# A change to a kernel

A Trainium2 kernel in raw Bass. Each change is traced through the code before it is run; then its result is given, and at the end why.

## The inputs

From the reference program:

~~~python
kernel_name = 'mk_gps_d2_gnn_r8_309ef2'
~~~

The reference program's inputs, by name, type and shape:

~~~text
x: float32 [1250, 1024]
src: int32 [20000]
dst: int32 [20000]
edge_type_2: int32 [20000]
L0_gnn_W: float32 [1024, 1024]
L0_gnn_b: float32 [1024]
L0_mix_W_qkv: float32 [1024, 3072]
L0_mix_gamma: float32 [1024]
L0_mix_beta: float32 [1024]
L0_mix_W_out: float32 [1024, 1024]
L0_mix_b_out: float32 [1024]
L0_ffn_w_gate: int32 [384, 1024]
L0_ffn_w_up: int32 [384, 1024]
L0_ffn_w_down: int32 [1024, 384]
L1_gnn_ln_weight: float32 [1024]
L1_gnn_W_rel: float32 [2, 1024, 286]
L1_gnn_W_root: float32 [1024, 286]
L1_gnn_conv_bias: float32 [286]
L1_gnn_wo_weight: float32 [286, 1024]
L1_mix_w_qkv: float32 [3072, 1024]
L1_mix_w_out: float32 [1024, 1024]
L1_mix_b_out: float32 [1024]
L1_ffn_Wg: float32 [1024, 8]
L1_ffn_W1: float32 [8, 1024, 256]
L1_ffn_b1: float32 [8, 256]
L1_ffn_W2: float32 [8, 256, 1024]
L1_ffn_b2: float32 [8, 1024]
~~~

## The kernel

This version passes the check below. Parts that the changes do not touch are left out, as marked.

~~~python
from contextlib import ExitStack
import numpy as np
import concourse.bass as bass
from concourse import mybir
F32 = mybir.dt.float32
F16 = mybir.dt.float16
I16 = mybir.dt.int16
I32 = mybir.dt.int32
U32 = mybir.dt.uint32
ALU = mybir.AluOpType
ACT = mybir.ActivationFunctionType
AX = mybir.AxisListType
NODES, DIM, EDGES = 1250, 1024, 20000
TN, NT = 128, 10
NP = TN * NT
LAST = NODES - TN * (NT - 1)
KD = DIM // 128
HEADS, DH = 16, 64
PAIRS = HEADS // 2
CH = ((0, 512), (512, 512), (1024, NODES - 1024))
HID = 384
FF, FFP = 286, 288
YOFF = (0, 128, FFP - 128)
NREL = 2
NE, HE = 8, 256
SS, BS = 2.0**8, 2.0**4
MT, MC = (2 * NODES + NE + NE * 127) // 128, 28
BLOCK = (3, 4, 5, 6, 0, 1, 2, 7)
PIECE, PIECES = 512, NE * 4096 // 512
# ... lines 30 to 36 left out
XS, WS, QS, VS, OS0 = 2.0**10, 2.0**8, 2.0**3, 2.0**6, 2.0**6
PS = QS * QS * DH**0.5
OS1, GS, AS, HS, YS = 2.0**4, 2.0**6, 2.0**6, 2.0**4, 2.0**4
SLOTS = [("mix0_qkv", 3 * PAIRS // 2), ("gnn0", 4), ("mix0_out", 4), ("ffn_up", 3), ("ffn_down", 1),
         ("gnn1", 3), ("gnn1_out", 1), ("mix1_qkv", PAIRS), ("mix1_out", 4)]
ATT = 6 + 6 * NT
TILES = [("mix0", PAIRS * ATT + PAIRS // 2 * NT), ("gnn0", 4 * NT), ("mix0_out", 4 * NT), ("agg0", 2 * NT), ("ffn_up", 18),
# ... lines 44 to 46 left out
TURNS = [("ln0", NT), ("lnO", NT), ("agg0", 2 * NT), ("ln1", NT), ("ln2", NT), ("gnn1", NT), ("tO", NT), ("ln3", NT)]
def firsts(table):
    at, out = 0, {}
# ... lines 50 to 53 left out
SLOT0, TILE0, TURN0 = firsts(SLOTS), firsts(TILES), firsts(TURNS)
# ... lines 55 to 58 left out
        self.eng, self.sem, self.base, self.local, self.reg, self.per = eng, sem, 0, 0, None, 0
# ... lines 60 to 62 left out
    def link(self, ins):
        ins.then_inc(self.sem, 1)
        self.local += 1
        self.eng.wait_ge(self.sem, self.value())
# ... lines 67 to 74 left out
def build_program(nc, A, out):
    with ExitStack() as ctx:
# ... lines 77 to 92 left out
        def sem(name):
            return ctx.enter_context(nc.semaphore(name))
        SCR, S1 = 40960, 10240
# ... lines 96 to 101 left out
        R0, R2, R1 = part(0, SCR + 10240), part(SCR + 10240, 40960), part(SCR + 51200, 40960)
        WR = region("WR", 12288 + 4 * 6144)
        SR = region("SR", S1 + 29000)
# ... lines 105 to 109 left out
        wst, wsti = WR(0, F32, 3072), WR(0, I32, 3072)
        wh = [WR(12288 + 12288 * s, F16, 3072) for s in range(2)]
        wl = [WR(12288 + 12288 * s + 6144, F16, 3072) for s in range(2)]
# ... lines 113 to 155 left out
        Hl = [SR(S1 + 5760, F16, NT, FFP, parts=TN), R0(SCR, F16, NT, FFP, parts=TN)]
# ... lines 157 to 161 left out
        yTh, yTl = R2(12032, F16, 3, NP), R2(19712, F16, 3, NP)
        cbias = R2(30720, F32, FF, parts=TN)
        qf = [SR(S1 + 5120 * s, F32, NP) for s in range(2)]
# ... lines 165 to 173 stand in the diff
        gs = [SR(S1 + 20480 + 320 * j, F32, NT, NE, parts=TN) for j in range(8)]
        g1 = [SR(S1 + 23040 + 40 * j, F32, NT, parts=TN) for j in range(4)]
        wg_f = SR(S1 + 23200, F32, KD, NE)
        wg_h, wg_l = SR(S1 + 23456, F16, KD, NE), SR(S1 + 23584, F16, KD, NE)
        b2s, b1s = SR(S1 + 23712, F16, DIM), SR(S1 + 25760, F16, HE)
        hT = [SR(S1 + 26272 + 1024 * s, F16, 2, 2, 128) for s in range(2)]
        ident_h = SR(S1 + 28320, F16, 128)
        cf = SR(S1 + 28576, F32, 86)
        node_id, node_ok, node_far = cf[:, 0:10], cf[:, 10:20], cf[:, 20:40]
        row_q, row_e, block_step, iota_tf, gid = cf[:, 40:41], cf[:, 41:42], cf[:, 42:50], cf[:, 50:78], cf[:, 78:86]
        c16 = SR(4096, F16, 432)
        iota_q, before, ones_h, iota_t, ids_h = (c16[:, 0:128], c16[:, 128:256], c16[:, 256:384], c16[:, 384:412],
                                                 c16[:, 412:432])
# ... lines 187 to 196 left out
        til, upto, first_t, first_s = (SR(1840 + 32 * j, F32, NE) for j in range(4))
# ... lines 198 to 200 left out
        tile_e, tile_b = SR(2272, F32, MC, NE), SR(3168, F32, MC, NE)
        blk_f, exp_f, spare_q, id_f = (SR(5120 + 112 * j, F32, MC) for j in range(4))
        blk_i, idx = SR(5568, I32, MC), SR(5680, U32, MC)
# ... lines 204 to 210 stand in the diff
        hr = [WR(34816 + 1024 * j, F16, 2, HE) for j in range(2)]
        WB = RB(2048, F16, NE, 8192)
        ident = sb("ident", [128, 128], F32)
# ... lines 214 to 220 left out
        units = sb("units", [128, 4], F32)
# ... lines 222 to 232 left out
        ps = ctx.enter_context(nc.psum_tensor("ps", [128, 4, 512], F32))
        pt = ctx.enter_context(nc.psum_tensor("pt", [128, 2, 2, 512], F32))
        pth = [pt[:, s, :, :].rearrange("p b c -> p (b c)").bitcast(F16).rearrange("p (b k n) -> p b k n", b=2, k=KD)
# ... lines 236 to 241 left out
        rows_d = nc.dram_tensor("rows_split", (NP, 2 * DIM), F16, kind="Internal").ap()
        moe_d = nc.dram_tensor("moe_split", (NE, 128, 8192), F16, kind="Internal").ap()
# ... lines 244 to 249 left out
        mm_done = sem("mm_done")
        evac = sem("evac")
# ... lines 252 to 260 left out
        turn_done = sem("turn_done")
# ... lines 262 to 300 left out
        pw_loaded = [sem("pw_loaded0"), sem("pw_loaded1")]
        pw_split, pw_saved = sem("pw_split"), [sem("pw_saved0"), sem("pw_saved1")]
        xr_hi, xr_ready, xr_saved = sem("xr_hi"), sem("xr_ready"), [sem("xr_saved0"), sem("xr_saved1")]
        sel_ready, pos_done, free_ready, fill_done = (sem("sel_ready"), sem("pos_done"), sem("free_ready"),
                                                      sem("fill_done"))
# ... lines 306 to 312 stand in the diff
        y_made, y_out = sem("y_made"), [sem("y_out0"), sem("y_out1")]
        summed = [sem("summed0"), sem("summed1")]
        stored = sem("stored")
        block = ctx.enter_context(nc.Block())
        def load(eng, n, dst, src):
            if not isinstance(n, int) or n > 0:
                eng.wait_ge(w_split, n)
            eng.dma_start(dst, src).then_inc(w_loaded, 16)
        def rows_of(i):
            return TN if i < NT - 1 else LAST
        def one(ap):
            return ap.rearrange("a p n -> p (a n)")
# ... lines 325 to 352 left out
        def norm_scale(pool, ch, stage, i):
            pool.wait_ge(mv_ready, NORM0[stage] + i + 1)
            at = slice(i, i + 1)
# ... lines 356 to 358 left out
            nc.gpsimd.tensor_tensor(nbias[:, at], negm[:, at], rstd[:, at], ALU.mult).then_inc(st_ready, 1)
        def turn_lows(dve, stage, i, s, hi, lo, scale):
            dve.wait_ge(turn_hi, i + (H0[stage] + 1))
            nc.vector.scalar_tensor_tensor(nodes_of(lo, i), turn_view(s), scale, nodes_of(hi, i),
                                           ALU.mult, ALU.subtract).then_inc(turn_lo, 1)
        def norm_dve(dve, ch, stage, hi, lo, scale, src=X):
# ... lines 365 to 373 left out
        def copy_one(act, stage, i, hi, scale):
            act.wait_ge(turn_done, TURN0[stage] + i + 1)
# ... lines 376 to 383 left out
        def turn8(s, src=None):
# ... lines 385 to 387 left out
            t.then_inc(turn_done, 1)
        def wait_ring(pe, T):
            if not isinstance(T, int) or T >= 4:
                pe.wait_ge(evac, T - 3)
        def three(o, terms):
            n, first = len(terms), None
            for k, (ah, al, bh, bl) in enumerate(terms):
                m = nc.tensor.matmul(o, ah, bh, start=(k == 0), stop=False)
                first = first or m
                nc.tensor.matmul(o, ah, bl, start=False, stop=False)
                m = nc.tensor.matmul(o, al, bh, start=False, stop=(k == n - 1))
            return first, m
        def gemm_nodes(pe, n, T, b, s, xh, xl, nk, width, chunks, kparts=None, tiles=range(NT)):
# ... lines 401 to 403 left out
            for i in tiles:
                for c in range(chunks):
                    t = i * chunks + c
                    wait_ring(pe, T + t)
                    cols, at = slice(c * width, (c + 1) * width), slice(i * TN, (i + 1) * TN)
# ... lines 409 to 413 left out
                    m.then_inc(mm_done, 1)
        def unit(pe, n, t, o, xh, xl, i):
            pe.wait_ge(w_split, n + 1)
            Wh, Wl = (w[n % 2][:, 0:2048].rearrange("p (k n) -> p k n", k=KD) for w in (wh, wl))
            at = slice(i * TN, (i + 1) * TN)
# ... lines 419 to 421 left out
            m.then_inc(mm_done, 1)
# ... lines 423 to 428 left out
        def gemm_features(pe, T, b, Wh, Wl, xh, xl, begin=False):
            for c, (off, w) in enumerate(CH):
# ... lines 431 to 435 left out
                m.then_inc(mm_done, 1)
# ... lines 437 to 441 left out
        def add_to_x(dve, T, b, i, cols, scale):
            dve.wait_ge(mm_done, T + 1)
# ... lines 444 to 454 left out
        def v0_pe_one(pe, d, T, i):
# ... lines 456 to 459 left out
            at = slice(i * TN, (i + 1) * TN)
# ... lines 461 to 508 left out
        def qk0_dve_one(dve, T, t):
# ... lines 510 to 512 left out
            nc.vector.scalar_tensor_tensor(scr[2 * j + 1][:, off:off + w], ps[:, (T + t) % 4, 0:w],
                                           QS / (XS * WS), scr[2 * j][:, off:off + w],
                                           ALU.mult, ALU.subtract).then_inc(evac, 1)
# ... lines 516 to 532 left out
        def attn_pe(pe, p, T, s):
            units = [(g, kb) for g in range(6) for kb in range(NT)]
            V, v0 = values_of(p)
            def score(u):
# ... lines 537 to 543 left out
                nc.tensor.matmul(o, keys, Qst[s][h][1][:, off:off + w],
                                 start=False, stop=True).then_inc(mm_done, 1)
# ... lines 546 to 567 left out
        def fold_pe(pe, p, h):
# ... lines 569 to 571 left out
            for i in range(NT):
                o, at = pt[0:TN, 1, i // 5, i % 5 * DH:(i % 5 + 1) * DH], slice(i * TN, (i + 1) * TN)
# ... lines 574 to 576 left out
        def attn_act(act, p, T, s):
            for u in range(60):
# ... lines 579 to 581 left out
                act.wait_ge(mm_done, T + (u + 1))
# ... lines 583 to 601 left out
        def acc_dve(dve, p, g):
# ... lines 603 to 605 left out
            nc.vector.scalar_tensor_tensor(otl[h][:, off:off + w], pt[:, 0, g % 2, 0:w], 1.0 / (PS * VS),
                                           oth[h][:, off:off + w], ALU.mult, ALU.subtract).then_inc(acc_out, 1)
# ... lines 608 to 612 left out
        def attn_dve(dve, p, T, s):
            for u in range(6 * NT):
                w, r = CH[GROUPS[u // NT][1]][1], rows_of(u % NT)
                dve.wait_ge(hi_done, T + (u + 1))
                nc.vector.scalar_tensor_tensor(Pl[u % 4][0:r, 0:w], ps[0:r, (T + u) % 4, 0:w], 0.0, Ph[u % 4][0:r, 0:w],
                                               ALU.max, ALU.subtract).then_inc(evac, 1)
# ... lines 619 to 632 left out
        def pairs1(eng, first, second, chain=None, per=0):
# ... lines 634 to 642 left out
            if chain:
                chain.leave(PAIRS // 2 - 1)
            p = PAIRS - 2
# ... lines 646 to 651 stand in the diff
                    w = CH[t][1]
                    view = lambda a, w=w: a[:, 0:w]
                else:
# ... lines 655 to 658 left out
        def _(pe):
# ... lines 660 to 703 left out
            def turn(i):
                s = i % 2
                pe.wait_ge(z_ready, Z0["agg0"] + i + 1)
                for a in range(2):
# ... lines 708 to 712 left out
                    t.then_inc(turn_done, 1)
            def gather(i, c):
                s, T = i % 2, T0 + 2 * i + c
                if c == 0:
                    pe.wait_ge(at_lo, i + 1)
                wait_ring(pe, T)
                _, m = three(ps[0:TN, T % 4, :],
                             [(ATh[s][:, k], ATl[s][:, k], G0[:, 0, k, c * 512:(c + 1) * 512],
                               G0[:, 1, k, c * 512:(c + 1) * 512]) for k in range(NT)])
                m.then_inc(mm_done, 1)
# ... lines 723 to 727 left out
            def ffn_up(u, h):
# ... lines 729 to 739 left out
                m.then_inc(mm_done, 1)
# ... lines 741 to 783 left out
            with pe.Fori(0, NT // 2) as q:
                for r in range(NREL):
                    pe.wait_ge(c_lo, q * 2 + (r + 1))
                    for l in range(2):
                        t = 3 * NT + 2 * r + l
                        wait_ring(pe, q * 4 + (T0 + t))
                        at = slice(l * TN, (l + 1) * TN)
                        _, m = three(ps[0:TN, (T0 + t) % 4, 0:FFP],
                                     [(Bh[r][:, k, at], Bl[r][:, k, at], Hh[r][:, k], Hl[r][:, k])
                                      for k in range(NT)])
                        m.then_inc(mm_done, 1)
            pe.wait_ge(y_done, 1)
            r0 = TURN0["gnn1"]
            for i in range(NT):
# ... lines 798 to 801 left out
                t.then_inc(turn_done, 1)
# ... lines 803 to 806 left out
            def qkv1(p, T, b, s):
                pe.wait_ge(w_split, p + (SLOT0["mix1_qkv"] + 1))
# ... lines 809 to 811 left out
                for i in range(NT):
                    wait_ring(pe, T + (3 + i))
                    at = slice(i * TN, (i + 1) * TN)
                    _, m = three(ps[0:TN, (b + 3 + i) % 4, 0:256],
                                 [(XTh[:, k, at], XTl[:, k, at], W[0][:, k, 128:384], W[1][:, k, 128:384])
                                  for k in range(KD)])
                    m.then_inc(mm_done, 1)
            def attend1(p, T, b, s):
# ... lines 820 to 825 left out
                for a in range(5):
# ... lines 827 to 831 left out
                    m.then_inc(mm_done, 1)
# ... lines 833 to 850 left out
                pe.wait_ge(turn_lo, r0 + i + 1)
                out1(0, i)
# ... lines 853 to 875 stand in the diff
            nc.tensor.matmul(ps[:, 1, 0:W], before, sel.rearrange("p i e -> p (i e)"), start=True, stop=False)
            for j in range(NT):
                m = nc.tensor.matmul(ps[:, 1, (j + 1) * NE:W].rearrange("p (i e) -> p i e", e=NE), ones_h,
                                     sel[:, j:j + 1].to_broadcast([128, NT - j, NE]), start=False, stop=(j == NT - 1))
# ... lines 880 to 884 left out
            for j in range(2 * NT):
                nc.tensor.matmul(ps[:, 2, 0:3 * MC], hotA[:, j], valB[:, j].rearrange("p a t -> p (a t)"),
                                 start=(j == 0), stop=False)
            pe.wait_ge(hotf_ready, 1)
            for j in range(2 * NE):
                m = nc.tensor.matmul(ps[:, 2, 0:MC], hotF[:, j], valF[:, j // NE, j % NE],
# ... lines 891 to 903 stand in the diff
            def up(t, e):
                pe.wait_ge(blk_loaded[min(t, NE - 1)], 16)
# ... lines 906 to 910 left out
                def w(at):
                    return WB[:, bass.ds(e, 1), at:at + HE].rearrange("p a n -> p (a n)")
# ... lines 913 to 930 left out
            def down(t, e, c):
# ... lines 932 to 935 left out
                def w(at):
                    return WB[:, bass.ds(e, 1), at:at + 512].rearrange("p a n -> p (a n)")
                o, h = ps[:, 2 + c, :], hT[t % 2]
                nc.tensor.matmul(o, pick_e[:, 1, t:t + 1].to_broadcast([128, 128]), b2s[:, c * 512:(c + 1) * 512],
                                 start=True, stop=False)
                for k in range(2):
                    hi, lo = 4096 + k * DIM + c * 512, 6144 + k * DIM + c * 512
                    nc.tensor.matmul(o, h[:, 0, k], w(hi), start=False, stop=False)
                    nc.tensor.matmul(o, h[:, 0, k], w(lo), start=False, stop=False)
                    m = nc.tensor.matmul(o, h[:, 1, k], w(hi), start=False, stop=(k == 1))
# ... lines 946 to 952 stand in the diff
            hidden_turn(0)
            for t in range(MT):
# ... lines 955 to 968 stand in the diff
            for i in range(2):
                norm_one(act, "ln0", i)
            for i in range(NT + 3):
                if i < NT:
                    copy_one(act, "ln0", i, XTh, XS)
# ... lines 974 to 989 left out
            for i in range(NT):
                for u in range(4 * i, 4 * i + 4):
                    g_high(u)
                act.wait_ge(turn_done, r0 + i + 1)
# ... lines 994 to 1004 left out
            with act.Fori(0, NT // 2) as j:
                for s in range(2):
                    i = j * 2 + s
                    act.wait_ge(t_ready, i + 1)
                    act.wait_ge(mm_done, i * 2 + (T0 - 2))
# ... lines 1010 to 1016 left out
            for u in range(9):
                T = TILE0["ffn_up"] + 2 * u
                w = CH[UP[u][1]][1]
                act.wait_ge(mm_done, T + 1)
                if u >= 2:
                    act.wait_ge(h_done, u - 1)
                nc.scalar.activation(sg[u % 2][:, 0:w], ps[:, T % 4, 0:w], ACT.Silu,
                                     scale=1.0 / (127.0 * XS)).then_inc(sg_ready, 1)
# ... lines 1025 to 1040 left out
            for r in range(NREL):
                for i in range(NT):
                    T = T0 + r * NT + i
                    act.wait_ge(mm_done, T + 1)
# ... lines 1045 to 1049 left out
            with act.Fori(0, NT // 2) as q:
                for r in range(NREL):
                    act.wait_ge(c_loaded[r], q * 16 + 16)
                    act.wait_ge(mm_done, q * 4 + (TILE0["gnn1"] + 3 * NT + 2 * r - 2))
# ... lines 1054 to 1057 left out
            for i in range(NT):
                act.wait_ge(turn_done, r0 + i + 1)
                nc.scalar.activation(yTh[:, :, i * TN:(i + 1) * TN], turn_view(i % 2, 3), ACT.Copy,
                                     scale=YS).then_inc(turn_hi, 1)
            def soft(T, b, E, s, view):
                e = s
                act.wait_ge(mm_done, T + 1)
                if not isinstance(E, int) or E >= 2:
                    act.wait_ge(k_done, E - 1)
                nc.scalar.activation(view(er[e]), view(ps[:, b % 4, :]), ACT.Relu,
                                     scale=1.0 / (XS * WS)).then_inc(e_relu, 1)
# ... lines 1069 to 1071 left out
            act.wait_ge(evac, TILE0["mix1_out"])
# ... lines 1073 to 1075 left out
            def copy3(i):
                act.wait_ge(turn_done, TURN0["ln3"] + i + 1)
                if i >= 3:
                    act.wait_ge(gate_done, i - 2)
                nc.scalar.activation(XM[i % 3][0].rearrange("p (b k) n -> p b k n", b=2), turn_view(i % 2), ACT.Copy,
                                     scale=XS).then_inc(turn_hi, 1)
            for i in range(NT):
# ... lines 1083 to 1089 left out
                nc.scalar.activation(xr[i % 2][:, 0], z[i % 2][:, 0:DIM], ACT.Copy, scale=XS).then_inc(xr_hi, 1)
# ... lines 1091 to 1093 left out
            nc.scalar.activation(gs[2], gs[1], ACT.Exp).then_inc(g_exp, 1)
            def rows_hi(t):
                act.wait_ge(xt_done, t + 1)
                if t >= 2:
                    act.wait_ge(u_done, t - 1)
                nc.scalar.activation(xT[t % 2][:, 0], pth[t % 2][:, 0], ACT.Copy).then_inc(xt_hi, 1)
            def up_hi(t):
# ... lines 1101 to 1103 left out
                nc.scalar.activation(hr[t % 2][:, 0], ps[:, 0, 0:HE], ACT.Relu, scale=1.0 / (XS * WS)).then_inc(u_hi, 1)
# ... lines 1105 to 1130 left out
        def _(pool):
# ... lines 1132 to 1157 left out
            def split_begin(n, width, scale):
                if not isinstance(n, int) or n >= 2:
                    pool.wait_ge(slot_begun, n)
                if scale == 1.0:
                    pool.wait_ge(w_float, n - SLOT0["ffn_up"] + 1)
# ... lines 1163 to 1173 left out
            def split_low(s, width):
                g.tensor_tensor(wl[s][:, 0:width], wst[:, 0:width], wh[s][:, 0:width], ALU.subtract).then_inc(w_split, 1)
            def split(n, s, width, scale=WS):
                split_begin(n, width, scale)
                if width == KD * FF:
                    split_gain(width)
                if scale != 1.0:
                    split_scale(width)
                split_high(s, width)
                split_low(s, width)
            def split_loop(n0, count, width):
                with pool.Fori(0, count // 2) as j:
                    ch.enter(j, 4)
                    for s in range(2):
                        split(j * 2 + (n0 + s), (n0 + s) % 2, width)
                ch.leave(count // 2)
# ... lines 1190 to 1196 left out
            for i in range(NT):
                norm_scale(pool, ch, "ln0", i)
                if i == 1:
                    split_begin(0, 2048, WS)
                    split_scale(2048)
                if i == 2:
# ... lines 1203 to 1208 stand in the diff
                if n == 2:
                    pool.wait_ge(e_pos, 1)
                    pool.wait_ge(e_clear, 16)
# ... lines 1212 to 1218 stand in the diff
            def gain(i):
                v = z[i % 2][:, 0:DIM]
                pool.wait_ge(z_normed, i + 1)
# ... lines 1222 to 1235 left out
            pool.wait_ge(mm_done, TILE0["mix0_out"])
# ... lines 1237 to 1243 left out
            for i in range(NT):
                pool.wait_ge(at_hi, i + 1)
                g.tensor_tensor(ATl[i % 2], t32, ATh[i % 2], ALU.subtract).then_inc(at_lo, 1)
# ... lines 1247 to 1265 left out
            def residual(i):
                pool.wait_ge(z_ready, Z0["ln2"] + i + 1)
                g.tensor_tensor(X[:, i], X[:, i], z[i % 2][:, 0:DIM], ALU.add).then_inc(zx_added, 1)
# ... lines 1269 to 1283 left out
                    residual(i - 1)
            pool.wait_ge(ms_ready, 1)
            g.tensor_tensor(ssq[:, :], ssq[:, :], halves[:, :], ALU.pow).then_inc(ms_root, 1)
# ... lines 1287 to 1304 stand in the diff
                split(n, n % 2, 2048)
            for i in range(NT):
# ... lines 1307 to 1316 stand in the diff
                    pool.wait_ge(summed[c], 16 * t)
                g.indirect_dma_start(out2, bass.IndirectOffsetOnAxis(idx2[:, c, t:t + 1], 0),
                                     yo[t % 3][:, c * 512:(c + 1) * 512], None,
                                     compute_op=ALU.add).then_inc(summed[c], 16)
# ... lines 1321 to 1333 stand in the diff
        def _(sp):
            for j, n in enumerate(("src", "dst", "edge_type_2")):
                sp.dma_start(ei[:, j], A[n].rearrange("(p t) -> p t", p=EP)).then_inc(e_loaded, 16)
            def x_rows(i):
                return A["x"][i * TN:i * TN + rows_of(i)]
            for i in range(NT):
# ... lines 1340 to 1342 left out
                if i == 1:
                    load(sp, 0, wst[:, 0:2048], A["w_mix0"][0])
# ... lines 1345 to 1350 stand in the diff
                    if n < SLOT0["gnn0"]:
                        load(sp, n, wst[:, 0:2048], A["w_mix0"][n])
# ... lines 1353 to 1358 stand in the diff
            load(sp, 13, wst[:, 0:2048], A["w_gnn0"][1])
            sp.wait_ge(e_moved, 16 * ET)
            sp.dma_start(bias_g, A["L0_gnn_b"].unsqueeze(0).to_broadcast([TN, DIM])).then_inc(gb_loaded, 16)
            sp.wait_ge(b_loaded, 32)
            sp.dma_start(bias_o, A["L0_mix_b_out"].unsqueeze(0).to_broadcast([TN, DIM])).then_inc(b_loaded, 16)
            sp.wait_ge(fold_out, HEADS)
            sp.dma_start(es, edges_d.rearrange("(t p q) c -> p t q c", p=128, q=4)).then_inc(e_back, 16)
            for i in range(NT):
# ... lines 1367 to 1374 left out
                sp.wait_ge(turn_done, TURN0["lnO"] + i + 1)
# ... lines 1376 to 1379 left out
            sp.wait_ge(mm_done, TILE0["agg0"])
# ... lines 1381 to 1390 left out
            sp.wait_ge(mm_done, TILE0["gnn1"])
            sp.dma_start(cbias, A["L1_gnn_conv_bias"].unsqueeze(0).to_broadcast([TN, FF])).then_inc(l_loaded, 16)
            for n in (25, 26):
                load(sp, n, wst[:, 0:KD * FF], A["w_gnn1"][n - SLOT0["gnn1"]])
            sp.wait_ge(w_split, SLOT0["gnn1_out"])
            sp.dma_start(wst, A["w_gnn1_out"]).then_inc(w_loaded, 16)
# ... lines 1397 to 1399 left out
            with sp.Fori(1, 5) as q:
                for r in range(NREL):
# ... lines 1402 to 1430 stand in the diff
                load(sp, n, wst[:, 0:2048], A["w_out1"][n - SLOT0["mix1_out"]])
            sp.wait_ge(turn_done, TURN0["tO"] + NT)
            sp.wait_ge(b2_clear, 1)
            for r in (0, 32):
                sp.dma_start(b2r[r:r + NE], A["L1_ffn_b2"]).then_inc(b2_loaded, 16)
                sp.dma_start(b1r[r:r + NE], A["L1_ffn_b1"]).then_inc(b2_loaded, 16)
            sp.dma_start(wg_f, A["L1_ffn_Wg"].rearrange("(k p) e -> p k e", p=128)).then_inc(gate_w, 16)
            sp.dma_start(cf, A["route_f"]).then_inc(gate_w, 16)
            sp.dma_start(c16, A["route_h"]).then_inc(gate_w, 16)
            def block_load(e):
                sp.dma_start(WB[:, BLOCK[e]], moe_d[e]).then_inc(blk_loaded[e], 16)
            block_load(0)
            block_load(1)
            for i in range(NT):
                sp.wait_ge(evac, TILE0["mix1_out"] + 3 * NT + i + 1)
# ... lines 1446 to 1452 left out
            sp.wait_ge(mm_done, TILE0["mix1_out"] + 4 * NT)
# ... lines 1454 to 1457 left out
            for c in range(2):
                sp.wait_ge(summed[c], 16 * MT)
        @block.vector
        def _(dve):
# ... lines 1462 to 1499 left out
            v.tensor_tensor(small[:, 0, 1:NB], small[:, 1, 1:NB], small[:, 1, 0:NB - 1],
                            ALU.subtract).then_inc(e_total, 1)
# ... lines 1502 to 1526 left out
            def g_sum(u):
                T, cols = T0 + u, slice(u // NT * 256, u // NT * 256 + 256)
                dve.wait_ge(mm_done, T + 1)
# ... lines 1530 to 1533 left out
            def g_low(u):
                dve.wait_ge(evac, T0 + u + 1)
                dve.wait_ge(g_hi, u + 1)
                stt(gstage[u % 4][:, 1], gtmp[u % 2], GS, gstage[u % 4][:, 0], ALU.mult,
                    ALU.subtract).then_inc(g_ready, 1)
# ... lines 1539 to 1686 left out
            v.tensor_scalar(rn[:, 1], ssq[:, :], HS / (XS * WS), None, ALU.mult).then_inc(rn_ready, 1)
# ... lines 1688 to 1693 left out
            for i in range(NT):
                T = T0 + i
                dve.wait_ge(mm_done, T + 1)
                stt(y[:, i, 0:FF], ps[0:TN, T % 4, 0:FF], rn[:, 0, i:i + 1], cbias, ALU.mult,
                    ALU.add).then_inc(evac, 1)
            for r in range(NREL):
                for i in range(NT):
                    T = T0 + (r + 1) * NT + i
                    dve.wait_ge(h_hi, r * NT + i + 1)
                    stt(Hl[r][:, i, 0:FF], ps[0:TN, T % 4, 0:FF], rn[:, 1, i:i + 1], Hh[r][:, i, 0:FF],
                        ALU.mult, ALU.subtract).then_inc(evac, 1)
            dve.wait_ge(evac, T0 + 3 * NT)
            v.engine_nop().then_inc(h_done, 2 * NT)
            def low(u, r):
                dve.wait_ge(c_hi, u + 1)
                v.tensor_tensor(Bl[r], Bi[r], Bh[r], ALU.subtract).then_inc(c_lo, 1)
            def mean_add(q, r, c0):
                for l in range(2):
                    t = 3 * NT + 2 * r + l
                    T, b = q * 4 + (T0 + t), (T0 + t) % 4
                    dve.wait_ge(mm_done, T + 1)
# ... lines 1715 to 1736 left out
            for i in range(NT):
                dve.wait_ge(turn_hi, H0["gnn1"] + i + 1)
                at = slice(i * TN, (i + 1) * TN)
                stt(yTl[:, :, at], turn_view(i % 2, 3), YS, yTh[:, :, at], ALU.mult,
                    ALU.subtract).then_inc(turn_lo, 1)
# ... lines 1742 to 1745 left out
            dve.wait_ge(turn_hi, H0["gnn1"] + NT)
# ... lines 1747 to 1767 left out
            def second1(p, T, b, s):
# ... lines 1769 to 1775 left out
                for a in range(5):
                    dve.wait_ge(mm_done, T + (a + 1))
# ... lines 1778 to 1782 left out
                    v.tensor_tensor(O1[:, 2 * a:2 * a + 2, bass.ds(p * 128, 128)]
                                    .rearrange("p l (h d) -> p l h d", h=2),
                                    o[:, :, 0:128].rearrange("p l (h d) -> p l h d", h=2),
                                    dd.unsqueeze(3).to_broadcast([TN, 2, 2, DH]), ALU.mult).then_inc(evac, 1)
# ... lines 1787 to 1807 left out
            stt(b2s[32:32 + NE], b2r[32:32 + NE], BS, b2s[32:32 + NE], ALU.mult,
                ALU.subtract).then_inc(b2_split, 1)
            dve.wait_ge(gate_w, 48)
            ch.link(v.tensor_scalar(wg_h, wg_f, WS, None, ALU.mult))
            stt(wg_l, wg_f, WS, wg_h, ALU.mult, ALU.subtract).then_inc(gate_split, 1)
            def row_low(i):
                dve.wait_ge(xr_hi, i + 1)
                stt(xr[i % 2][:, 1], z[i % 2][:, 0:DIM], XS, xr[i % 2][:, 0], ALU.mult, ALU.subtract).then_inc(xr_ready, 1)
            def low3(i):
# ... lines 1817 to 1823 stand in the diff
                if k >= 2:
                    row_low(k - 2)
                if k >= 4:
# ... lines 1827 to 1831 left out
                low3(k)
            def wide(a):
                return a.unsqueeze(2).to_broadcast([TN, NT, NE])
# ... lines 1835 to 1842 stand in the diff
            ch.link(v.tensor_reduce(g1[1], gs[2], AX.X, ALU.add))
            ch.link(v.reciprocal(g1[1], g1[1]))
            ch.link(v.tensor_tensor(gs[3], gs[2], wide(g1[1]), ALU.mult))
            def pick(p, o, top):
                ch.link(v.tensor_reduce(top, p, AX.X, ALU.max))
                ch.link(v.tensor_tensor(gs[4], p, wide(top), ALU.is_equal))
                ch.link(v.tensor_tensor(gs[4], gs[4], revs, ALU.mult))
                ch.link(v.tensor_reduce(g1[0], gs[4], AX.X, ALU.max))
# ... lines 1851 to 1855 left out
            v.tensor_tensor(sel[:, 0:NT], gs[6], gs[7], ALU.add).then_inc(sel_ready, 1)
# ... lines 1857 to 1896 left out
            for j, a in enumerate((ids_h, sv_h, sv_l)):
                m = v.tensor_tensor(valB[:, :, j], eqB, along(a, MC), ALU.mult)
# ... lines 1899 to 1903 left out
            ch.link(v.tensor_scalar(last_t, upto, -1.0, None, ALU.add))
            ch.link(v.tensor_tensor(eqF, each(iota_t, NE), along(last_t, MC), ALU.is_equal))
# ... lines 1906 to 1919 stand in the diff
            v.tensor_scalar(idx2[:, 0], id_f, 2.0, None, ALU.mult)
            v.tensor_scalar(idx2[:, 1], id_f, 2.0, 1.0, ALU.mult, ALU.add)
            ch.link(v.tensor_copy(sc_s, ps[:, 2, MC:2 * MC]))
            ch.link(v.tensor_tensor(sc_s, ps[:, 2, 2 * MC:3 * MC], sc_s, ALU.add))
            v.tensor_scalar(sc, sc_s, 1.0 / (SS * WS), None, ALU.mult).then_inc(sc_ready, 1)
            def rows_lo(t):
                dve.wait_ge(xt_done, t + 1)
                if t >= 2:
                    dve.wait_ge(u_done, t - 1)
                v.tensor_copy(xT[t % 2][:, 1], pth[t % 2][:, 1]).then_inc(xt_lo, 1)
            def up_lo(t):
                dve.wait_ge(u_hi, t + 1)
                ch.link(v.tensor_scalar(hm[t % 2], ps[:, 0, 0:HE], 1.0 / (XS * WS), 0.0, ALU.mult, ALU.max))
                v.tensor_tensor(hr[t % 2][:, 1], hm[t % 2], hr[t % 2][:, 0], ALU.subtract).then_inc(u_lo, 1)
# ... lines 1934 to 1958 left out
def lay_out(inputs):
# ... lines 1960 to 1977 left out
    gate, up = (kp(np.asarray(inputs[n]).T).reshape(128, KD, 3, 128) for n in ("L0_ffn_w_gate", "L0_ffn_w_up"))
# ... lines 1979 to 2006 left out
def kernel(**inputs):
# ... lines 2008 to 2011 left out
    A = {n: nc.dram_tensor(f"in_{n}", v.shape, mybir.dt.from_np(v.dtype), kind="ExternalInput").ap()
# ... lines 2013 to 2017 left out
~~~

## The check

Each version is built for the chip and then run in the instruction-level simulator with its race detector on. The run must end, and the outputs must be finite and agree with the reference within bounds. A version can fail by a data race, a semaphore race, a deadlock, NaN or inf, wrong values, a read of memory that it has not written, or a refusal by the build. The simulator fills memory that was never written with NaN and refuses most reads of bytes that still belong to an earlier tile.

## Change 1, to the kernel above

~~~diff
--- before.py
+++ after.py
@@ -165,9 +165,8 @@
         kf = [SR(S1 + 10240 + 5120 * s, F32, NT, 128, parts=TN) for s in range(2)]
         vf = [SR(S1 + 20480, F32, NT, 129, parts=TN), R0(SCR, F32, NT, 129, parts=TN)]
         er = [SR(2048 * j, F32, 512) for j in range(4)]
-        pst = [SR(S1 + 25640, F32, PIECE), SR(8192, F32, PIECE)]
-        psh = [R0(SCR + 5160 + 2048 * s, F16, PIECE) for s in range(2)]
-        psl = [R0(SCR + 6184 + 2048 * s, F16, PIECE) for s in range(2)]
+        pst = [wst[:, 2048 + PIECE * s:2048 + PIECE * (s + 1)] for s in range(2)]
+        psh, psl = [w[:, 2048:2048 + PIECE] for w in wh], [w[:, 2048:2048 + PIECE] for w in wl]
         XM = [[SR(S1 + 4096 * j + 2048 * h, F16, KD, TN) for h in range(2)] for j in range(3)]
         xr = [SR(S1 + 12288 + 4096 * s, F16, 2, DIM) for s in range(2)]
         b2r, b1r = SR(S1 + 12288, F32, DIM), SR(S1 + 16384, F32, HE)
@@ -204,7 +203,8 @@
         idx2 = SR(5792, U32, 2, MC)
         pick_e = SR(6016, F16, 2, MC)
         sc_s, sc = SR(6128, F32, MC), SR(6240, F32, MC)
-        xg = [WR(4096 * j, F16, 2, DIM) for j in range(3)]
+        xg = [WR(4096 * j, F16, 2, DIM) for j in range(3)] + [SR(S1 + 4096 * j, F16, 2, DIM) for j in range(2)]
+        NG = len(xg)
         yo = [WR(12288 + 4096 * j, F32, DIM) for j in range(3)]
         xT = [WR(24576 + 4096 * j, F16, 2, KD, 128) for j in range(2)]
         hm = [WR(32768 + 1024 * j, F32, HE) for j in range(2)]
@@ -306,7 +306,7 @@
         hot_ready, hotf_ready, route_done = sem("hot_ready"), sem("hotf_ready"), sem("route_done")
         blk_ready, idx_ready, sc_ready = sem("blk_ready"), sem("idx_ready"), sem("sc_ready")
         blk_loaded = [sem(f"blk_loaded{e}") for e in range(NE)]
-        xg_loaded = [sem(f"xg_loaded{j}") for j in range(3)]
+        xg_loaded = [sem(f"xg_loaded{j}") for j in range(NG)]
         xt_done, xt_hi, xt_lo = sem("xt_done"), sem("xt_hi"), sem("xt_lo")
         u_done, u_hi, u_lo = sem("u_done"), sem("u_hi"), sem("u_lo")
         ht_done, ht_hi, ht_lo = sem("ht_done"), sem("ht_hi"), sem("ht_lo")
@@ -646,6 +646,9 @@
             first(p + 1, T0 + 13 + 18 * p, T0 + 13 + 18 * p, 1)
             second(p, T0 + 26 + 18 * p, T0 + 26 + 18 * p, 0)
             second(p + 1, T0 + 13 + 18 * (p + 1), T0 + 13 + 18 * (p + 1), 1)
+        GB = (TILE0["mix1_out"] + 4 * NT) % 4
+        def pieces_of(p):
+            return range((p - 1) * PIECES // (PAIRS - 1), p * PIECES // (PAIRS - 1))
         def soft_tiles(soft, p, T, b, s):
             for t in range(13):
                 if t < 3:
@@ -853,23 +856,26 @@
             for c in (1, 2):
                 for i in range(NT):
                     out1(c, i)
-            def gate(i):
+            def gate(i, b):
                 pe.wait_ge(turn_lo, r3 + i + 1)
-                _, m = three(ps[0:TN, 0, 256 + i * NE:256 + (i + 1) * NE],
+                _, m = three(ps[0:TN, b, 256 + i * NE:256 + (i + 1) * NE],
                              [(XM[i % 3][0][:, k], XM[i % 3][1][:, k], wg_h[:, k], wg_l[:, k]) for k in range(KD)])
                 m.then_inc(gate_done, 1)
             for i in range(NT):
                 out1(3, i)
                 if i >= 3:
                     turn3(i - 3)
-                if i == 4:
+                if i == 5:
                     pe.wait_ge(gate_split, 1)
-                if i >= 4:
-                    gate(i - 4)
+                if i >= 5:
+                    t = T0 + 3 * NT + i + 1
+                    wait_ring(pe, t)
+                    gate(i - 5, t % 4)
             for i in range(NT - 3, NT):
                 turn3(i)
-                gate(i - 1)
-            gate(NT - 1)
+                gate(i - 2, GB)
+            for i in (NT - 2, NT - 1):
+                gate(i, GB)
             pe.wait_ge(evac, TILE0["mix1_out"] + 4 * NT)
             pe.wait_ge(sel_ready, 1)
             W = (NT + 1) * NE
@@ -891,13 +897,13 @@
                                      start=False, stop=(j == 2 * NE - 1))
             m.then_inc(route_done, 1)
             def rows_turn(t):
-                pe.wait_ge(xg_loaded[t % 3], 16 * (t // 3) + 16)
+                pe.wait_ge(xg_loaded[t % NG], 16 * (t // NG) + 16)
                 if t >= 2:
                     pe.wait_ge(xt_hi, t - 1)
                     pe.wait_ge(xt_lo, t - 1)
                 for b in range(2):
                     for k in range(KD):
-                        m = nc.tensor.transpose(pth[t % 2][:, b, k], xg[t % 3][:, b, k * 128:(k + 1) * 128], ident_h)
+                        m = nc.tensor.transpose(pth[t % 2][:, b, k], xg[t % NG][:, b, k * 128:(k + 1) * 128], ident_h)
                 m.then_inc(xt_done, 1)
             def block_of(t):
                 return nc.tensor.value_load(blk_i[0:1, t:t + 1], min_val=0, max_val=NE - 1)
@@ -946,7 +952,7 @@
                 m.then_inc(y_made, 1)
             pe.wait_ge(blk_ready, 1)
             pe.wait_ge(b2_split, 1)
-            e = block_of(0)
+            e, e1 = block_of(0), block_of(1)
             rows_turn(0)
             up(0, e)
             rows_turn(1)
@@ -955,14 +961,13 @@
                 if t + 2 < MT:
                     rows_turn(t + 2)
                 if t + 1 < MT:
-                    e1 = block_of(t + 1)
                     up(t + 1, e1)
                 down(t, e, 0)
+                e2 = block_of(t + 2) if t + 2 < MT else None
                 if t + 1 < MT:
                     hidden_turn(t + 1)
                 down(t, e, 1)
-                if t + 1 < MT:
-                    e = e1
+                e, e1 = e1, e2
         @block.scalar
         def _(act):
             T0 = TILE0["mix0"]
@@ -1203,6 +1208,14 @@
                     split_high(0, 2048)
                 if i == 4:
                     split_low(0, 2048)
+            def piece(p):
+                s = p % 2
+                pool.wait_ge(pw_loaded[s], 16 * (p // 2) + 16)
+                ch.link(g.tensor_tensor(pst[s], pst[s], units[:, 2:3].to_broadcast([128, PIECE]), ALU.mult))
+                if p >= 2:
+                    pool.wait_ge(pw_saved[s], 32 * (p // 2))
+                ch.link(g.tensor_tensor(psh[s], pst[s], units[:, 3:4].to_broadcast([128, PIECE]), ALU.mult))
+                g.tensor_tensor(psl[s], pst[s], psh[s], ALU.subtract).then_inc(pw_split, 1)
             split(1, 1, 2048)
             for n in range(2, 12):
                 split(n, n % 2, 2048)
@@ -1212,7 +1225,13 @@
                 for t in range((n - 2) * ET // 10, (n - 1) * ET // 10):
                     g.indirect_dma_start(edges_d, bass.IndirectOffsetOnAxis(pos[:, t:t + 1], 0),
                                          rec[:, t, :], None).then_inc(e_moved, 16)
+                for p in range(1, PAIRS):
+                    if n == (3 * p + 4) // 2:
+                        for k in pieces_of(p):
+                            piece(k)
             split(12, 0, 2048)
+            for k in pieces_of(PAIRS - 1):
+                piece(k)
             pool.wait_ge(b_loaded, 32)
             def scale(i):
                 norm_scale(pool, ch, "lnO", i)
@@ -1287,18 +1306,7 @@
             split(25, 1, KD * FF)
             split(26, 0, KD * FF)
             split(27, 1, 3072)
-            def piece(p):
-                s = p % 2
-                pool.wait_ge(pw_loaded[s], 16 * (p // 2) + 16)
-                ch.link(g.tensor_tensor(pst[s], pst[s], units[:, 2:3].to_broadcast([128, PIECE]), ALU.mult))
-                if p >= 2:
-                    pool.wait_ge(pw_saved[s], 32 * (p // 2))
-                ch.link(g.tensor_tensor(psh[s], pst[s], units[:, 3:4].to_broadcast([128, PIECE]), ALU.mult))
-                g.tensor_tensor(psl[s], pst[s], psh[s], ALU.subtract).then_inc(pw_split, 1)
-            for j in range(PAIRS):
-                split(28 + j, j % 2, 3072)
-                for p in range(j * PIECES // PAIRS, (j + 1) * PIECES // PAIRS):
-                    piece(p)
+            split_loop(28, 8, 3072)
             split(36, 0, 2048)
             add_bias(4, bcast[1])
             for n in (37, 38, 39):
@@ -1307,10 +1315,10 @@
                 norm_scale(pool, ch, "ln3", i)
             out2 = out.rearrange("n (c d) -> (n c) d", c=2)
             def gather(t):
-                if t >= 3:
-                    pool.wait_ge(xt_done, t - 2)
-                g.indirect_dma_start(xg[t % 3].rearrange("p b n -> p (b n)"), None, rows_d,
-                                     bass.IndirectOffsetOnAxis(idx[:, t:t + 1], 0)).then_inc(xg_loaded[t % 3], 16)
+                if t >= NG:
+                    pool.wait_ge(xt_done, t - NG + 1)
+                g.indirect_dma_start(xg[t % NG].rearrange("p b n -> p (b n)"), None, rows_d,
+                                     bass.IndirectOffsetOnAxis(idx[:, t:t + 1], 0)).then_inc(xg_loaded[t % NG], 16)
             def add_rows(t, c):
                 pool.wait_ge(y_out[c], t + 1)
                 if t >= 1:
@@ -1321,13 +1329,13 @@
             pool.wait_ge(idx_ready, 1)
             for s in range(2):
                 pool.wait_ge(xr_saved[s], 16 * (NT // 2))
-            for t in range(3):
+            for t in range(NG - 1):
                 gather(t)
             pool.wait_ge(sc_ready, 1)
             pool.wait_ge(stored, 16 * NT)
             for t in range(MT):
-                if t + 3 < MT:
-                    gather(t + 3)
+                if t + NG - 1 < MT:
+                    gather(t + NG - 1)
                 for c in range(2):
                     add_rows(t, c)
         @block.sync
@@ -1345,6 +1353,14 @@
             sp.dma_start(lnw[:, :], A["ln_weight"]).then_inc(lnw_loaded, 16)
             for n in (1, 2):
                 load(sp, n, wst[:, 0:2048], A["w_mix0"][n])
+            def piece_load(p):
+                sp.dma_start(pst[p % 2], A["w_moe"][p // 4, :, p % 4 * PIECE:(p % 4 + 1) * PIECE]
+                             ).then_inc(pw_loaded[p % 2], 16)
+            def piece_save(p):
+                at = p % 8 // 4 * 4096 + p % 4 * PIECE
+                sp.wait_ge(pw_split, p + 1)
+                sp.dma_start(moe_d[p // 8, :, at:at + PIECE], psh[p % 2]).then_inc(pw_saved[p % 2], 16)
+                sp.dma_start(moe_d[p // 8, :, at + 2048:at + 2048 + PIECE], psl[p % 2]).then_inc(pw_saved[p % 2], 16)
             shuffle(sp, 0, 0)
             for p in range(1, PAIRS):
                 for n in range((3 * p + 3) // 2, (3 * p + 6) // 2):
@@ -1353,6 +1369,15 @@
                     else:
                         load(sp, n, wst[:, 0:2048], A["w_gnn0"][n - SLOT0["gnn0"]])
                 shuffle(sp, p, p % 2)
+                if p == 1:
+                    for k in range(2):
+                        piece_load(k)
+                for k in pieces_of(p):
+                    piece_save(k)
+                    if k + 2 < PIECES:
+                        piece_load(k + 2)
+            for s in range(2):
+                sp.wait_ge(pw_saved[s], 16 * PIECES)
             sp.wait_ge(shuffled, SHUF * PAIRS)
             for j, n in enumerate(("L0_mix_gamma", "L0_mix_beta")):
                 sp.dma_start(bcast[j], A[n].unsqueeze(0).to_broadcast([TN, DIM])).then_inc(b_loaded, 16)
@@ -1402,29 +1427,9 @@
                     sp.wait_ge(c_lo, q * 2 + (r - 1))
                     sp.dma_start(Bi[r], bv[r, bass.ds(q, 1)].rearrange("q p b c -> p (q b) c")
                                  ).then_inc(c_loaded[r], 16)
-            def piece_load(p):
-                sp.dma_start(pst[p % 2], A["w_moe"][p // 4, :, p % 4 * PIECE:(p % 4 + 1) * PIECE]
-                             ).then_inc(pw_loaded[p % 2], 16)
-            def piece_save(p):
-                at = p % 8 // 4 * 4096 + p % 4 * PIECE
-                sp.wait_ge(pw_split, p + 1)
-                sp.dma_start(moe_d[p // 8, :, at:at + PIECE], psh[p % 2]).then_inc(pw_saved[p % 2], 16)
-                sp.dma_start(moe_d[p // 8, :, at + 2048:at + 2048 + PIECE], psl[p % 2]).then_inc(pw_saved[p % 2], 16)
-            load(sp, SLOT0["mix1_qkv"], wst, A["w_mix1"][0])
-            sp.wait_ge(turn_done, TURN0["gnn1"] + NT)
-            for p in range(2):
-                piece_load(p)
-            for j in range(PAIRS):
-                if j + 1 < PAIRS:
-                    load(sp, SLOT0["mix1_qkv"] + j + 1, wst, A["w_mix1"][j + 1])
-                else:
-                    load(sp, SLOT0["mix1_out"], wst[:, 0:2048], A["w_out1"][0])
-                for p in range(j * PIECES // PAIRS, (j + 1) * PIECES // PAIRS):
-                    piece_save(p)
-                    if p + 2 < PIECES:
-                        piece_load(p + 2)
-            for s in range(2):
-                sp.wait_ge(pw_saved[s], 16 * PIECES)
+            with sp.Fori(0, PAIRS) as i:
+                load(sp, i + SLOT0["mix1_qkv"], wst, one(A["w_mix1"][bass.ds(i, 1)]))
+            load(sp, SLOT0["mix1_out"], wst[:, 0:2048], A["w_out1"][0])
             sp.wait_ge(evac, TILE0["mix1_out"])
             sp.dma_start(bcast[1], A["L1_mix_b_out"].unsqueeze(0).to_broadcast([TN, DIM])).then_inc(b_loaded, 16)
             for n in (37, 38, 39):
@@ -1817,7 +1822,14 @@
                 dve.wait_ge(turn_hi, i + (H0["ln3"] + 1))
                 hi, lo = (a.rearrange("p (b k) n -> p b k n", b=2) for a in XM[i % 3])
                 stt(lo, turn_view(i % 2), XS, hi, ALU.mult, ALU.subtract).then_inc(turn_lo, 1)
+            def logits(at, b):
+                return v.tensor_scalar(gs[0][:, at], ps[0:TN, b, 256:256 + NT * NE]
+                                       .rearrange("p (i e) -> p i e", e=NE)[:, at], 1.0 / (XS * WS), None, ALU.mult)
             for k in range(NT):
+                if k >= 6:
+                    t = TILE0["mix1_out"] + 3 * NT + k
+                    dve.wait_ge(mm_done, t + 1)
+                    logits(slice(k - 6, k - 5), t % 4)
                 out1(3, k)
                 dve.wait_ge(evac, TILE0["mix1_out"] + 3 * NT + k + 1)
                 norm_stats(ch, k, X[:, k])
@@ -1835,8 +1847,7 @@
             revs = gid.unsqueeze(1).to_broadcast([TN, NT, NE])
             dve.wait_ge(gate_done, NT)
             ch.link(v.memset(sel, 0.0))
-            ch.link(v.tensor_scalar(gs[0], ps[0:TN, 0, 256:256 + NT * NE].rearrange("p (i e) -> p i e", e=NE),
-                                    1.0 / (XS * WS), None, ALU.mult))
+            ch.link(logits(slice(4, NT), GB))
             ch.link(v.tensor_reduce(g1[0], gs[0], AX.X, ALU.max))
             v.tensor_tensor(gs[1], gs[0], wide(g1[0]), ALU.subtract).then_inc(g_mask, 1)
             dve.wait_ge(g_exp, 1)
@@ -1906,14 +1917,14 @@
             for i in range(2):
                 m = v.tensor_scalar(valF[:, i], eqF, node_id[:, i:i + 1], None, ALU.mult)
             m.then_inc(hotf_ready, 1)
+            ch.link(v.tensor_scalar(spare_q, iota_tf, upto[:, NE - 1:NE], row_q, ALU.is_ge, ALU.mult))
+            dve.wait_ge(route_done, 1)
+            ch.link(v.tensor_tensor(id_f, ps[:, 2, 0:MC], spare_q, ALU.add))
+            v.tensor_copy(idx, id_f).then_inc(idx_ready, 1)
             ch.link(v.tensor_tensor(tile_e, along(iota_tf, NE), each(first_t, MC), ALU.is_ge))
             ch.link(v.tensor_tensor(tile_b, tile_e, each(block_step, MC), ALU.mult))
             ch.link(v.tensor_reduce(blk_f, tile_b, AX.X, ALU.add))
             ch.link(v.tensor_reduce(exp_f, tile_e, AX.X, ALU.add))
-            ch.link(v.tensor_scalar(spare_q, iota_tf, upto[:, NE - 1:NE], row_q, ALU.is_ge, ALU.mult))
-            dve.wait_ge(route_done, 1)
-            ch.link(v.tensor_tensor(id_f, ps[:, 2, 0:MC], spare_q, ALU.add))
-            v.tensor_copy(idx, id_f).then_inc(idx_ready, 1)
             v.tensor_copy(blk_i, blk_f)
             v.tensor_scalar(pick_e[:, 0], exp_f, row_e, XS, ALU.is_equal, ALU.mult)
             v.tensor_scalar(pick_e[:, 1], exp_f, row_e, WS / BS, ALU.is_equal, ALU.mult).then_inc(blk_ready, 1)
~~~

### Trace

1. Hunks in order.
 - `pst`, `psh`, `psl` move to columns 2048 up of `wst`, `wh`, `wl`.
 - `xg` gets two slots at S1 and S1+4096, and `NG` = 5.
 - `xg_loaded` becomes five semaphores.
 - `GB` and `pieces_of` are added.
 - PE `gate(i, b)` is one iteration later, with a bank argument and a ring wait.
 - `rows_turn` goes modulo NG. `block_of` is issued a tile earlier.
 - Pool pieces move from the mix1 splits to the mix0 splits, and slots 28 to 35 use `split_loop`.
 - Gathers run four ahead.
 - SP piece loads and saves move beside the mix0 shuffles, and the mix1 loads become a Fori.
 - DVE `logits` takes slices, and the `idx` computation precedes the block computation.

2. Piece bytes. `pst[s]` is WR bytes 8192+2048s to 10240+2048s. `psh[s]` starts at 12288+12288s+4096, 1024 bytes. In this stage loads and splits are 2048 wide: fp32 bytes 0 to 8192 of `wst`, fp16 bytes 0 to 4096 of `wh`. They are disjoint. The first wider slot is ffn_down, slot 23, and SP passes `sp.wait_ge(pw_saved[s], 16 * PIECES)` before it issues load 13. Each parity has 32 pieces with two DMAs of 16: 32·32 = 1024 = 16·64. Whether another early tile aliases these columns, and who writes `units[:, 2:4]` first, stands in left-out lines.

3. Piece counts. PIECES = 64, so `pieces_of` gives 0-8, 9-17, 18-26, 27-35, 36-44, 45-53, 54-63. On Pool, `n == (3 * p + 4) // 2` gives 3, 5, 6, 8, 9, 11 for p = 1 to 6; p = 7 gives 12, which the loop does not reach, and it follows `split(12, ...)`. All 64 pieces run once. SP preloads 0 and 1, then save k is followed by load k+2. Piece 9 needs `pw_loaded[1]` ≥ 80: loads 1, 3, 5, 7, 9, all issued by save 7. Load k+2 follows `pw_split` ≥ k+1, which rises on the last reader of `pst`. Piece k waits for `32 * (k // 2)`, every earlier save of its parity. No partial sum can meet these waits.

4. Can Pool, SP and PE lock? Pool stops in pieces of p until SP passes shuffle p. Pair p needs slots up to (3p+2)//2: slot 2 for p=1, slot 11 for p=7. SP loads slots up to (3p+4)//2 before shuffle p, and Pool has split exactly those before the pieces. `slot_begun` ≥ n for the last one: n=3 needs slot 2 begun, in pair 1; n=11 needs slot 10, pair 6; n=12 needs slot 11, pair 7. None needs a later pair. SP never needs a split that lies behind the pieces it is serving. The cycle does not form.

5. mix1 weights. SLOT0["mix1_qkv"] = 12+4+4+3+1+3+1 = 28. The SP Fori passes a non-integer n, so `load` waits `w_split` ≥ i+28. `one(A["w_mix1"][bass.ds(i, 1)])` gives [128, 3072], the shape of `wst`. `split_loop(28, 8, 3072)` uses slots 28 to 35 with parity s. `ch.enter(j, 4)` promises four links per pass; `split_scale` and `split_high` must link twice per split, which matches a chain of scale, high, low, though their bodies are left out. The removed wait on `turn_done` protected the old piece bytes in SR and R0; load 28 writes only `wst`, guarded by `w_split` ≥ 28. `block_load` reads `moe_d` on SP after the completed save waits.

6. Gate banks. At i the gate has t = T0+30+i+1 and `wait_ring` asks `evac` ≥ t-3, so tile t-4, the last tenant of that bank, has left. For i=5: t = T0+36, gate 0. On DVE at k=6 the logits use t = T0+36, same bank, slice 0; `mm_done` ≥ t+1 comes from out1(3,6), issued after gate 0. For k=9: gate 3 at i=8, t = T0+39. Gate 4 at i=9 has t = T0+40, bank `GB`; gates 5 to 9 also use `GB`, matching `logits(slice(4, NT), GB)`.

7. Does PE collide with the logits read, or wipe it? After out1(3,k), the bank is next written for t+4, which waits for `evac` of tile t, raised by DVE's evacuation after the logits in its FIFO. Out1 has a width of 256 (2048/8), the gate columns begin at 256. Its `start` clears bits and not data, as the Trainium skill states for PSUM, and gate k-6 is already a finished group. In `GB`, the last DVE read of tile T0+36 is covered by `evac` ≥ T0+37; T0+37 to T0+39 are in other banks. The final read waits for `gate_done` = NT. Later PE writes to banks 1, 2 and 0 follow `sel_ready`. Clean.

8. Does the later gate starve `XM`? `copy3(i)` waits for gate i-3. PE at i=9 turns 6, whose pt slot needs copies of 4, which need gate 1, issued at i=6. In the tail turn 9 needs copy 7, needing gate 4, issued at i=9. Gates 8 and 9 need copies held by gates 5 and 6. DVE at k=6 needs gate 0, so low3(0), which sits behind `if k >= 4`; the printed guard suggests iteration 4. `wait_ring` at i needs only DVE iteration i-3. No cycle.

9. `gs[0]` is written earlier, S1+20480 to 20800. `vf[0]` covered it, but it also covers `wg_f` at S1+23200, and SP fills that after the tO turns; DVE has passed `gate_w` ≥ 48. `xr[1]` ends at S1+20480 exactly. The unlinked slice writes precede several linked operations and the linked last slice before the reduction.

10. `xg[3]`, `xg[4]` cover `XM[0]`, `XM[1]`. The first gather follows `idx_ready`, after `route_done`, after all gates. Could the one-hot tiles, of unseen address, lie there? Their PE reads end by `route_done`, and the DVE work after `idx_ready` touches `tile_e`, `tile_b`, `first_t`, `blk_f`, `exp_f`, `blk_i`, `pick_e`, `id_f`, `idx2`, `sc_s`, `sc`, all below SR 6400, and reads slices of `cf`, at S1+28576. `gather(5)` waits `xt_done` ≥ 1, which is turn 0, the reader of slot 0. Gather 26 waits 22, turn 21, slot 1. `rows_turn(26)` waits 16·5+16 = 96 on slot 1: tiles 1, 6, 11, 16, 21, 26. Right.

11. DVE reorder: `spare_q` and `id_f` are linked before use, `blk_f` and `exp_f` linked before `blk_i` and `pick_e`, and `blk_ready` is last. The scale reads from bank 2 still follow `blk_ready`; down(0) needs the hidden tile's low part, made by DVE after those reads. Registers: e, e1, e2 give three live; MT = 27, loads 0 to 26, the same total. Up gets the value of t+1, down that of t.

12. Weighing. Nothing printed fails. The riskiest new access is the DVE `logits` read from a ring bank during output tiles, closed by `dve.wait_ge(mm_done, t + 1)` and `wait_ring(pe, t)`. The residue is unseen aliasing of the weight tails and the early contents of `units`. The forecast is a pass.

Verdict before the run: it passes the check (chance of passing: 82 in 100).

### Result

The version passed the check. It also gave the right result on a Trainium2 chip.

## Why change 1 passed

A near version failed with a data race:

~~~text
PsumBankConflict: PSUM bank conflict (core 0): DVE READ(ps) and the earlier PE WRITE(ps) both use PSUM bank 0, partitions 0-31, and nothing orders them: the earlier instruction is PE instruction #13847 and engine DVE is only synchronized with PE instructions through #13828.
Prior Instruction I-14366 :  PE Matmult out=[dt.float32@ps_set+264:[[2048, 128], [1, 8]]] in=[dt.float16@SR_set+16936:[[19620, 128], [1, 8]], dt.float16@SR_set+7552:[[19620, 128], [1, 128]]] start_tensor_calc=False stop_tensor_calc=False tile_size=(128, 128) tile_position=(0, 0) 
[cut]
~~~

From that version to this one:

~~~diff
--- before.py
+++ after.py
@@ -647,4 +647,5 @@
             second(p, T0 + 26 + 18 * p, T0 + 26 + 18 * p, 0)
             second(p + 1, T0 + 13 + 18 * (p + 1), T0 + 13 + 18 * (p + 1), 1)
+        GB = (TILE0["mix1_out"] + 4 * NT) % 4
         def pieces_of(p):
             return range((p - 1) * PIECES // (PAIRS - 1), p * PIECES // (PAIRS - 1))
@@ -856,7 +857,7 @@
                 for i in range(NT):
                     out1(c, i)
-            def gate(i):
+            def gate(i, b):
                 pe.wait_ge(turn_lo, r3 + i + 1)
-                _, m = three(ps[0:TN, 0, 256 + i * NE:256 + (i + 1) * NE],
+                _, m = three(ps[0:TN, b, 256 + i * NE:256 + (i + 1) * NE],
                              [(XM[i % 3][0][:, k], XM[i % 3][1][:, k], wg_h[:, k], wg_l[:, k]) for k in range(KD)])
                 m.then_inc(gate_done, 1)
@@ -868,10 +869,12 @@
                     pe.wait_ge(gate_split, 1)
                 if i >= 5:
-                    gate(i - 5)
+                    t = T0 + 3 * NT + i + 1
+                    wait_ring(pe, t)
+                    gate(i - 5, t % 4)
             for i in range(NT - 3, NT):
                 turn3(i)
-                gate(i - 2)
+                gate(i - 2, GB)
             for i in (NT - 2, NT - 1):
-                gate(i)
+                gate(i, GB)
             pe.wait_ge(evac, TILE0["mix1_out"] + 4 * NT)
             pe.wait_ge(sel_ready, 1)
@@ -1820,5 +1823,12 @@
                 hi, lo = (a.rearrange("p (b k) n -> p b k n", b=2) for a in XM[i % 3])
                 stt(lo, turn_view(i % 2), XS, hi, ALU.mult, ALU.subtract).then_inc(turn_lo, 1)
+            def logits(at, b):
+                return v.tensor_scalar(gs[0][:, at], ps[0:TN, b, 256:256 + NT * NE]
+                                       .rearrange("p (i e) -> p i e", e=NE)[:, at], 1.0 / (XS * WS), None, ALU.mult)
             for k in range(NT):
+                if k >= 6:
+                    t = TILE0["mix1_out"] + 3 * NT + k
+                    dve.wait_ge(mm_done, t + 1)
+                    logits(slice(k - 6, k - 5), t % 4)
                 out1(3, k)
                 dve.wait_ge(evac, TILE0["mix1_out"] + 3 * NT + k + 1)
@@ -1838,6 +1848,5 @@
             dve.wait_ge(gate_done, NT)
             ch.link(v.memset(sel, 0.0))
-            ch.link(v.tensor_scalar(gs[0], ps[0:TN, 0, 256:256 + NT * NE].rearrange("p (i e) -> p i e", e=NE),
-                                    1.0 / (XS * WS), None, ALU.mult))
+            ch.link(logits(slice(4, NT), GB))
             ch.link(v.tensor_reduce(g1[0], gs[0], AX.X, ALU.max))
             v.tensor_tensor(gs[1], gs[0], wide(g1[0]), ALU.subtract).then_inc(g_mask, 1)
~~~

The weak place is the gate product in a `ps` bank that DVE may be reading. The bank choice `gate(i - 5, t % 4)` with `t = T0 + 3 * NT + i + 1`, behind `wait_ring(pe, t)`, holds it: `evac` ≥ t-3 means tile t-4, the bank's last tenant, has been read. On DVE, `dve.wait_ge(mm_done, t + 1)` precedes the early logits read, and that output tile follows the gate in PE order. Gates 4 to 9 share `GB`.

The near version wrote every gate to bank 0 with no ring wait. Its message names `ps_set+264`, which is gate 1 (256+8). Operands at 7552 (`XM[1]` high, k=3) and 16936 (`wg_l`, k=3) make #13847 the gate's 11th matmul. With eight transposes before it, #13828 is likely the last matmul of `out1(3, 6)`, so DVE was likely reading that tile in bank 0.

With the lag at four, the gate at i=6 waited for `low3(2)`, likely issued after DVE's read at k=6; that guard is partly left out. A lag of five waits only for `low3(1)`.

The deciding rule is the message's and the Trainium skill's PSUM page's: different columns of one bank and quadrant still collide.

The trace in hindsight. The forecast was right. Steps 6 and 7 decided it: `wait_ring` frees the bank before the gate, and `mm_done` orders the logits read after it. Recounted: the gate at i=5 uses T0+36 and the one at i=9 uses T0+40; the 64 pieces split as nine each for six pairs and ten for the last; gather 26 waits for 22, and its slot reaches 96. Steps 2, 5, 8 and 10 leaned on left-out lines: `units` and aliasing, the link count of a split, the `low3` guard, and the one-hot addresses. The pass settles these for the simulator, and the right result on the chip agrees. Step 7 did not ask what the older fixed bank would have done; the near version's message answers that.

To carry over. When a change delays a PE product that shares a PSUM bank with a ring of output tiles, recount which DVE read its remaining waits still cover. Disjoint columns do not help; the write needs a wait that covers the DVE read of that bank's last tile, such as one on its evacuation.
